# A change to a kernel

A Trainium2 kernel in raw Bass. Each change is traced through the code before it is run; then its result is given, and at the end why.

## The inputs

From the reference program:

~~~python
kernel_name = 'mk_seq_postln_d1_jaxref_r4_a4c088'
~~~

The reference program's inputs, by name, type and shape:

~~~text
L0_attn_hidden_states: float32 [2, 2048, 256]
L0_attn_w_qkv: float32 [1024, 256]
L0_attn_w_gated: float32 [512, 256]
L0_attn_w_proj: float32 [256, 512]
L0_attn_decay: float32 [8]
L0_ffn_w_gate: float32 [704, 256]
L0_ffn_w_up: float32 [704, 256]
L0_ffn_w_down: float32 [256, 704]
~~~

## The kernel

This version passes the check below. Parts that the changes do not touch are left out, as marked.

~~~python
from contextlib import ExitStack
import numpy as np
import concourse.bass as bass
from concourse import mybir
from concourse.alu_op_type import AluOpType as ALU
F32 = mybir.dt.float32
BF16 = mybir.dt.bfloat16
F32R = mybir.dt.float32r
U32 = mybir.dt.uint32
I32 = mybir.dt.int32
ACT = mybir.ActivationFunctionType
AX = mybir.AxisListType
P = 128
BATCH, SEQ, DM = 2, 2048, 256
QK, VD, HEADS = 256, 512, 8
DQ, DV = QK // HEADS, VD // HEADS
FF = 704
BLOCK = 16
KC = DM // P
CHUNKS = SEQ // P
TILES = BATCH * CHUNKS
PAIRS = QK // 2
GROUPS = 2
PER = HEADS // GROUPS
WIN = 2 * QK + 2 * VD
BANK = 512
GU = 2 * FF
GU_TILES = GU // P
VC = VD // P
FC = -(-FF // P)
F_AT = [min(P * c, FF - P) for c in range(FC)]
F_OLD = FC * P - FF
EPS = 1e-5
FP4_MAX, SCALE_MIN = 6.0, 1e-12
TIE_DOWN = 1.0 + 2.0 ** -22
EXPONENT = 0x7F800000
ROUNDER_BY, ROUNDER_FROM = 0.75 * 2.0 ** 22, 1.125 * 2.0 ** 22
FP4_STEPS = 5
RSQRT_GUESS = 0x5F3759DF
POW_STEPS = 2 + P.bit_length() - 1
POW_PITCH = 264
LOOP_FROM, LOOP_TO = 3, TILES // 2 - 1
PIECES = 2 * (LOOP_TO - LOOP_FROM)
W4 = GU_TILES * DM + KC * FF
PIECE = W4 // PIECES
assert PIECE * PIECES == W4 and PIECE % BLOCK == 0
NORMS = HEADS + 1
ZEROED = 6
LAST_PAIR = 4
NORM_STEPS = 14
def slot(h):
    return 2 * (h % PER) + h // PER
def retention_ffn(nc, x_tok, x_feat, w_in, w_proj, w_gu, w_down, decay, tables, eye, pow_dram, out):
    with ExitStack() as ctx:
        def sb(name, shape, dt=F32):
            return ctx.enter_context(nc.sbuf_tensor(name, shape, dt))
        def psum(name, shape):
            return ctx.enter_context(nc.psum_tensor(name, shape, F32))
        def sem(name):
            return ctx.enter_context(nc.semaphore(name))
        proj = psum("proj", [P, 3, BANK])
        turn = psum("turn", [P, BANK])
        score = psum("score", [P, 2, BANK])
        mixed = psum("mixed", [P, BANK])
        upd_y = psum("upd_y", [P, GROUPS * DV + DM])
        upd = upd_y[:, 0:GROUPS * DV].rearrange("p (g v) -> p g v", v=DV)
        y = upd_y[:, GROUPS * DV:]
        ident = sb("ident", [P, P])
        win_hi = sb("win_hi", [P, KC, WIN], F32R)
        win_lo = sb("win_lo", [P, KC, WIN], F32R)
        w4 = sb("w4", [P, W4])
        wgu_hi = sb("wgu_hi", [P, KC, GU], F32R)
        wgu_lo = sb("wgu_lo", [P, KC, GU], F32R)
        powers = sb("powers", [HEADS, POW_PITCH])
        dcol = sb("dcol", [HEADS, 1])
        dq = sb("dq", [P, GROUPS, P])
        inv_count = sb("inv_count", [P, NORMS])
        shared = sb("shared", [P, 7 * HEADS * P])
        def views(buffer, *shapes):
            parts, at = [], 0
            for shape in shapes:
                size = int(np.prod(shape))
                axes = "abc"[:len(shape)]
                dims = dict(zip(axes, shape))
                flat = buffer[:, at:at + size]
                parts.append(flat if len(shape) == 1 else flat.rearrange(f"p ({' '.join(axes)}) -> p {' '.join(axes)}", **dims))
                at += size
            return parts
        rot, vs, gate, gated, state_bd, ret, dmask = views(
            shared, (2, 2 * QK), (2, VD), (2, VD), (2, VD), (2, GROUPS, PER * DV), (HEADS, P), (HEADS, P))
        xf = sb("xf", [P, 2, KC, P])
        x_hi = sb("x_hi", [P, 2, KC, P], F32R)
        x_lo = sb("x_lo", [P, 2, KC, P], F32R)
        xt = sb("xt", [P, 2, DM])
        tab = sb("tab", [P, 2, 2, PAIRS])
        qk = sb("qk", [P, 2, 2, PAIRS])
        qk_cos = sb("qk_cos", [P, 2, 2, PAIRS])
        qk_sin = sb("qk_sin", [P, 2, 2, PAIRS])
        qkT = sb("qkT", [P, 2 * GROUPS, P])
        qdT = sb("qdT", [P, GROUPS, P])
# ... lines 101 to 118 left out
        resid = sb("resid", [P, 2, DM])
        x1 = sb("x1", [P, TILES, DM])
        def quantiser(name, cols, bufs, unit=None, rounder=None):
            unit = sb(name + "_unit", [P, bufs, cols]) if unit is None else unit
            rounder = sb(name + "_rounder", [P, bufs, cols]) if rounder is None else rounder
            return {"amax": sb(name + "_amax", [P, cols // BLOCK]), "inv": sb(name + "_inv", [P, cols // BLOCK]),
                    "scale": sb(name + "_scale", [P, bufs, cols // BLOCK]),
# ... lines 126 to 129 left out
        w_fp4 = quantiser("w", PIECE, 1)
        x_fp4 = quantiser("x", DM, 2)
        x_steps = sb("x_steps", [P, TILES, DM], BF16)
        x_scales = sb("x_scales", [P, TILES, DM // BLOCK])
        to_state = 2 * (2 * QK + 3 * VD)
        silu, h, hq, resid2, y_out, _, h_unit, h_rounder, xqT = views(
# ... lines 136 to 182 left out
        w4_down = w4[:, GU_TILES * DM:W4].rearrange("p (r k) -> p r k", k=FF)
        raw, wproj = views(x1[:].rearrange("p t k -> p (t k)"), (KC, WIN), (VC, DM))
        GU_COLS = [(BANK * j, min(BANK, GU - BANK * j)) for j in range(3)]
        G1 = FF - BANK
        U1 = BANK - G1
        GU_GROUPS = [(c, r, min(4, GU_TILES - r)) for c in range(KC) for r in range(0, GU_TILES, 4)]
        W_GROUPS = len(GU_GROUPS) + FC // 2
        W_FIRST = 3
# ... lines 191 to 193 left out
        def need(eng, s, value):
            if not (isinstance(value, int) and value <= 0):
                eng.wait_ge(s, value)
        def both_loops(eng, body, ffn_body, finish, turn_weights=None):
            first, last = 2 * LOOP_FROM, 2 * LOOP_TO
            for n in range(-2, first):
                body(n, n % 2, None)
            with eng.Fori(LOOP_FROM, LOOP_TO) as i:
                for b in range(2):
                    body(2 * i + b, b, 2 * i + b - first)
            for n in range(last, TILES):
                body(n, n % 2, None)
                if turn_weights is not None:
                    for group in range(W_FIRST) if n < TILES - 1 else range(W_FIRST, W_GROUPS):
                        turn_weights(group)
            ffn_body(-2, 0)
            ffn_body(-1, 1)
            for n in range(first):
                finish(n)
                ffn_body(n, n % 2)
            finish(first)
            with eng.Fori(LOOP_FROM, LOOP_TO) as i:
                for b in range(2):
                    ffn_body(2 * i + b, b)
            for n in range(last, TILES + 5):
                ffn_body(n, n % 2)
        def valid(n):
            return not isinstance(n, int) or 0 <= n < TILES
        def in_turn(n):
            return valid(n) and valid(n + 2)
        def carried(n):
            return valid(n) and valid(n + BATCH)
        def loads(n, b):
            return 16 * ((n - b) // 2 + 1) if isinstance(n, int) else 8 * (n - b) + 16
        block = ctx.enter_context(nc.Block())
        @block.sync
        def _(sp):
            def load_xf(c, b):
                n = 2 * c + b
                need(sp, x_hi_ready, n - 1)
                need(sp, x_lo_ready, n - 1)
                sp.dma_start(xf[:, b], xf_dram[c, b]).then_inc(ld_xf[b], 16)
            def load_xt(c, b):
                need(sp, resid_done, 2 * c + b - 1)
                sp.dma_start(xt[:, b], xt_dram[c, b]).then_inc(ld_xt[b], 16)
            def load_tab(c):
                need(sp, cos_done, 2 * c)
                need(sp, sin_done, 2 * c)
                sp.dma_start(tab[:], tab_dram[c]).then_inc(ld_tab, 16)
            load_xf(0, 0)
            sp.dma_start(dcol[:], decay.rearrange("(h a) -> h a", a=1)).then_inc(ld_decay, 16)
            load_xf(0, 1)
            load_tab(0)
            sp.dma_start(ident[:], eye).then_inc(ld_const, 16)
            sp.wait_ge(pow_step, POW_STEPS)
            sp.dma_start(pow_dram, powers[:].unsqueeze(1).to_broadcast([HEADS, P, POW_PITCH])).then_inc(pow_saved, 16)
            load_xf(1, 0)
            load_xf(1, 1)
            sp.wait_ge(pow_saved, 16)
            for g in range(GROUPS):
                src = bass.AP(tensor=pow_dram.tensor, offset=g * PER * P * POW_PITCH + P,
                             ap=[[POW_PITCH - 1, P], [P * POW_PITCH, PER], [1, P]])
                sp.dma_start(dmask[:].rearrange("p (j g) t -> p j g t", g=GROUPS)[:, :, g, :], src).then_inc(ld_mask, 16)
            for j in range(PER):
                src = bass.AP(tensor=pow_dram.tensor, offset=j * P * POW_PITCH + P + 1,
                             ap=[[0, DQ], [PER * P * POW_PITCH, GROUPS], [1, P]])
                sp.dma_start(dq[DQ * j:DQ * (j + 1)], src).then_inc(ld_mask, 16)
            for b in range(2):
                load_xt(0, b)
            sp.dma_start(wproj[:], w_proj.rearrange("(c p) n -> p c n", p=P)).then_inc(ld_proj, 16)
            sp.dma_start(w4_gu, w_gu.rearrange("(r p) k -> p r k", p=P)).then_inc(ld_w4, 16)
            sp.dma_start(w4_down, w_down.rearrange("(r p) k -> p r k", p=P)).then_inc(ld_w4, 16)
            load_tab(1)
            with sp.Fori(1, CHUNKS - 1) as c:
                load_xf(c + 1, 0)
                load_xf(c + 1, 1)
                load_xt(c, 0)
                load_tab(c + 1)
                load_xt(c, 1)
            for b in range(2):
                load_xt(CHUNKS - 1, b)
            def store(c, b):
                sp.wait_ge(out_ready, 2 * c + b + 1)
                sp.dma_start(out_dram[c, b], y_out[:, b]).then_inc(stored[b], 16)
            with sp.Fori(0, CHUNKS) as c:
                for b in range(2):
                    store(c, b)
            for b in range(2):
                sp.wait_ge(stored[b], 16 * CHUNKS)
        @block.scalar
        def _(act):
# ... lines 285 to 287 left out
            def split_x(n, b):
                act.wait_ge(ld_xf[b], loads(n, b))
                need(act, g_done, n - 1)
                act.activation(x_hi[:, b], xf[:, b], ACT.Copy).then_inc(x_hi_ready, 1)
            def copy_gatedT(n):
                act.wait_ge(gated_turned, n + 1)
                need(act, y_done, n)
                need(act, gatedT_lo_ready, n)
                act.activation(gatedT_hi[:], turn[:], ACT.Copy)
                act.activation(gatedT[:], turn[:], ACT.Copy).then_inc(gatedT_ready, 1)
            def copy_last_gatedT(n):
                act.wait_ge(gated_turned, n + 1)
                act.wait_ge(y_done, n)
                act.activation(gatedT_hi[:], turn[:], ACT.Copy).then_inc(gatedT_ready, 1)
            def copy_qk(n):
                act.wait_ge(qk_done, n + 1)
                need(act, cos_done, n)
                need(act, sin_done, n)
                act.activation(qk[:].rearrange("p a b j -> p (a b j)"), proj[:, 0], ACT.Copy).then_inc(qk_copied, 1)
            def make_rounder(q, n, b):
                act.wait_ge(q["step"], FP4_STEPS * (n + 1))
                act.activation(q["rounder"][:, b], q["rounder"][:, b], ACT.Copy, bias=ROUNDER_FROM, scale=ROUNDER_BY).then_inc(q["rounder_ready"], 1)
            def copy_qkT(n):
                act.wait_ge(turned, n + 1)
                need(act, scores_done, n)
                need(act, qd_ready, n)
                act.activation(qkT[:].rearrange("p c t -> p (c t)"), turn[:], ACT.Copy).then_inc(qkT_ready, 1)
            def copy_v(n, b):
                act.wait_ge(v_done, n + 1)
                need(act, upd_done, n - 1)
                act.activation(vs[:, b], proj[:, 1], ACT.Copy).then_inc(v_copied, 1)
            def open_gate(n, b):
                act.wait_ge(g_done, n + 1)
                need(act, gated_ready, n - 1)
                act.activation(gate[:, b], proj[:, 2], ACT.Silu).then_inc(gate_ready, 1)
            def normalise_heads(n):
                act.wait_ge(joint_ready, n + 1)
                need(act, gated_ready, n)
                for k in range(HEADS):
                    cols = slice(DV * k, DV * (k + 1))
                    last = act.activation(normed[:, cols], mixed[:, cols], ACT.Identity, bias=shift[:, k:k + 1], scale=rstd[:, k:k + 1])
                last.then_inc(normed_done, 1)
            def scale_state(n, b):
                need(act, state_summed, n)
                if isinstance(n, int) and n == 0:
                    act.wait_ge(zeroed, ZEROED)
                    act.wait_ge(ld_mask, 16 * (GROUPS + PER))
# ... lines 335 to 337 left out
            def norm_x1(n, b):
                act.wait_ge(joint_ready, n + 3)
                act.activation(x1[:, n], resid[:, b], ACT.Identity, bias=shift[:, HEADS:NORMS], scale=rstd[:, HEADS:NORMS]).then_inc(x1_ready, 1)
            def place_state(n, b):
                act.wait_ge(state_summed, n + 1)
                act.wait_ge(out_done, n + 1)
                for j in range(PER):
                    rows = slice(DQ * j, DQ * (j + 1))
                    last = act.activation(state_bd[rows, b, :, DV * j:DV * (j + 1)], state[rows, b], ACT.Copy)
                last.then_inc(state_placed, 1)
            def body(n, b, piece):
                if in_turn(n - 2):
                    copy_gatedT(n - 2)
                if valid(n + 1):
                    copy_qk(n + 1)
                if valid(n + 2) and not (isinstance(n, int) and n < 0):
                    split_x(n + 2, b)
                if valid(n + 1):
                    copy_v(n + 1, 1 - b)
                if valid(n):
                    copy_qkT(n)
                if valid(n - 1):
                    normalise_heads(n - 1)
                if valid(n - 3):
                    norm_x1(n - 3, 1 - b)
                if carried(n):
                    scale_state(n, b)
                if carried(n - 1):
                    place_state(n - 1, 1 - b)
                if valid(n + 1):
                    open_gate(n + 1, 1 - b)
                if valid(n - 4):
                    make_rounder(x_fp4, n - 4, b)
                if piece is not None:
                    make_rounder(w_fp4, piece, 0)
                if isinstance(n, int) and n == 0:
                    act.wait_ge(ld_proj, 16)
                    act.activation(wproj_hi[:], wproj, ACT.Copy).then_inc(wproj_hi_ready, 1)
# ... lines 376 to 381 left out
            def turn_weights(group):
# ... lines 383 to 388 left out
                src = proj[:, group % 3]
                old = DM if c + 2 == FC else BANK
                act.activation(wdown_hi[:, c:c + 2].rearrange("p c n -> p (c n)")[:, 0:old], src[:, 0:old], ACT.Copy).then_inc(w_hi_ready, 1)
                if old < BANK:
                    act.activation(wdown_hi[F_OLD:P, c + 1], src[F_OLD:P, old:BANK], ACT.Copy).then_inc(w_hi_ready, 1)
            def split_xq(n, b):
                act.wait_ge(xT_done, n + 1)
                need(act, gu_done[2], n - 1)
                need(act, xq_lo_ready, n)
                act.activation(xq_hi[:, b].rearrange("p c t -> p (c t)"), turn[:, 0:DM], ACT.Copy)
                act.activation(xqT, turn[:, 0:DM], ACT.Copy).then_inc(xq_hi_ready, 1)
            def open_ffn(n, part):
                act.wait_ge(gu_done[part], n + 1)
                need(act, h_done[1], n)
                cols = (0, BANK) if part == 0 else (BANK, FF)
                act.activation(silu[:, cols[0]:cols[1]], proj[:, part, 0:cols[1] - cols[0]], ACT.Silu).then_inc(silu_done[part], 1)
            def split_h(n, b):
                act.wait_ge(hT_done, n + 1)
                need(act, z_done, n - 1)
                act.activation(hT_hi[:, b, 0:BANK], score[:, 0], ACT.Copy)
                act.activation(hT_hi[:, b, BANK:], score[:, 1, 0:FC * P - BANK], ACT.Copy).then_inc(hT_hi_ready, 1)
            def norm_out(n, b):
                act.wait_ge(pair_ready, n + 4 - b)
                need(act, stored[b], loads(n, b) - 16)
                act.activation(y_out[:, b], resid2[:, b], ACT.Identity, bias=pair["shift"][:, b:b + 1], scale=pair["rstd"][:, b:b + 1]).then_inc(out_ready, 1)
            def norm_last_x1(n, b):
                act.wait_ge(pair_ready, 2)
                act.activation(x1[:, n], resid[:, b], ACT.Identity, bias=pair["shift"][:, b:b + 1], scale=pair["rstd"][:, b:b + 1]).then_inc(x1_ready, 1)
            def ffn_body(n, b):
                if valid(n):
                    open_ffn(n, 0)
                if valid(n + 1):
                    split_xq(n + 1, 1 - b)
                if valid(n - 3):
                    split_h(n - 3, 1 - b)
                if valid(n):
                    open_ffn(n, 1)
                if valid(n - 1):
                    make_rounder(h_fp4, n - 1, 1 - b)
                if valid(n - 5) and b == 0:
                    norm_out(n - 6, 0)
                    norm_out(n - 5, 1)
                if isinstance(n, int) and n == LAST_PAIR:
                    for tile in (TILES - 2, TILES - 1):
                        norm_last_x1(tile, tile % 2)
            def finish(n):
                if n == 0:
                    copy_gatedT(TILES - 2)
                elif n == 1:
                    normalise_heads(TILES - 1)
                    norm_x1(TILES - 3, (TILES - 3) % 2)
                    make_rounder(x_fp4, TILES - 4, 0)
                elif n == 2:
                    copy_last_gatedT(TILES - 1)
                elif n == 3:
                    make_rounder(x_fp4, TILES - 3, 1)
                elif n == 6:
                    for tile in (TILES - 2, TILES - 1):
                        make_rounder(x_fp4, tile, tile % 2)
            both_loops(act, body, ffn_body, finish, turn_weights)
        @block.vector
        def _(dve):
            dve.memset(powers[:], 0.0).then_inc(zeroed, 1)
            dve.memset(state[:], 0.0).then_inc(zeroed, 1)
            dve.memset(state_bd[:], 0.0).then_inc(zeroed, 1)
            dve.memset(stats[:], 1.0).then_inc(zeroed, 1)
            dve.memset(inv_count[:, 0:HEADS], 1.0 / DV).then_inc(zeroed, 1)
            dve.memset(inv_count[:, HEADS:NORMS], 1.0 / DM).then_inc(zeroed, 1)
            dve.wait_ge(zeroed, ZEROED)
            dve.memset(powers[:, P:P + 1], 1.0).then_inc(pow_step, 1)
            dve.wait_ge(ld_decay, 16)
            dve.tensor_copy(powers[:, P + 1:P + 2], dcol[:]).then_inc(pow_step, 1)
            m, steps = 1, 2
            while m < P:
                dve.wait_ge(pow_step, steps)
                dve.tensor_scalar(powers[:, P + 1 + m:P + 1 + 2 * m], powers[:, P + 1:P + 1 + m], powers[:, P + m:P + m + 1],
                                  None, ALU.mult).then_inc(pow_step, 1)
                m, steps = 2 * m, steps + 1
            def rotate_cos(n, b):
                dve.wait_ge(qk_copied, n + 1)
                dve.wait_ge(ld_tab, loads(n, b))
                need(dve, rot_ready, n)
                dve.tensor_tensor(qk_cos[:], qk[:], tab[:, 0].unsqueeze(2).to_broadcast([P, 2, 2, PAIRS]), ALU.mult).then_inc(cos_done, 1)
            def rotate_sum(n, b):
                dve.wait_ge(cos_done, n + 1)
                dve.wait_ge(sin_done, n + 1)
                need(dve, turned, n - 1)
                need(dve, kd_ready, n - 1)
                half = rot[:, b].rearrange("p (w h o e) -> p w h o e", w=2, h=HEADS, o=2)
                part = lambda t, o: t[:, :, o].rearrange("p w (h e) -> p w h e", h=HEADS)
                dve.tensor_tensor(half[:, :, :, 0], part(qk_cos, 0), part(qk_sin, 1), ALU.subtract)
                dve.tensor_tensor(half[:, :, :, 1], part(qk_cos, 1), part(qk_sin, 0), ALU.add).then_inc(rot_ready, 1)
            def decay_scores(n):
                dve.wait_ge(scores_done, n + 1)
                if isinstance(n, int) and n == 0:
                    dve.wait_ge(ld_mask, 16 * (GROUPS + PER))
                need(dve, out_done, n)
                dve.tensor_tensor(ret[:].rearrange("p h t -> p (h t)"), score[:].rearrange("p a t -> p (a t)"),
                                  dmask[:].rearrange("p h t -> p (h t)"), ALU.mult).then_inc(ret_ready, 1)
            def add_resid(n, b):
                dve.wait_ge(y_done, n + 1)
                dve.wait_ge(ld_xt[b], loads(n, b))
                need(dve, x1_ready, n - 1)
                dve.tensor_tensor(resid[:, b], y, xt[:, b], ALU.add).then_inc(resid_done, 1)
            def resid_stats(n, b):
                dve.wait_ge(resid_done, n + 1)
                dve.bn_stats(stats[:, HEADS], resid[:, b]).then_inc(resid_stats_done, 1)
            def head_stats(n):
                dve.wait_ge(out_done, n + 1)
                for k in range(HEADS):
                    last = dve.bn_stats(stats[:, k], mixed[:, DV * k:DV * (k + 1)])
                last.then_inc(head_stats_done, 1)
            def sum_state(n, b):
                dve.wait_ge(upd_done, n + 1)
                dve.wait_ge(state_scaled, n + 1)
                need(dve, state_placed, n - 1)
                dve.tensor_tensor(state[:, b], state_s[:], upd, ALU.add).then_inc(state_summed, 1)
            def mean_sums(st, t, step):
                dve.tensor_tensor(t["msum"][:], st[:, :, 1], st[:, :, 4], ALU.add)
                dve.tensor_tensor(t["mdif"][:], st[:, :, 1], st[:, :, 4], ALU.subtract)
                dve.tensor_tensor(t["m2"][:], st[:, :, 2], st[:, :, 5], ALU.add).then_inc(step, 1)
            def mean_parts(counts, t, step, done):
                dve.wait_ge(step, done + 1)
                dve.tensor_scalar(t["mean"][:], t["msum"][:], 0.5, None, ALU.mult)
                dve.scalar_tensor_tensor(t["rsq"][:], t["mdif"][:], 0.25, t["mdif"][:], ALU.mult, ALU.mult)
                dve.tensor_tensor(t["m2"][:], t["m2"][:], counts, ALU.mult).then_inc(step, 1)
            def variance(t, step, done):
                dve.wait_ge(step, done + 2)
                dve.scalar_tensor_tensor(t["var"][:], t["rsq"][:], EPS, t["m2"][:], ALU.add, ALU.add).then_inc(step, 1)
            def guess_shift(t, step, done):
                dve.wait_ge(step, done + 3)
                dve.tensor_scalar(t["rstd"][:].bitcast(U32), t["var"][:].bitcast(U32), 1, None, ALU.logical_shift_right).then_inc(step, 1)
            def guess(t, step, done):
                dve.wait_ge(step, done + 4)
                dve.tensor_scalar(t["rstd"][:].bitcast(I32), t["rstd"][:].bitcast(I32), -1.0, float(RSQRT_GUESS), ALU.mult, ALU.add).then_inc(step, 1)
            def newton_square(k, t, step, done):
                dve.wait_ge(step, done + 3 * k + 5)
                dve.tensor_tensor(t["rsq"][:], t["rstd"][:], t["rstd"][:], ALU.mult).then_inc(step, 1)
            def newton_product(k, t, step, done):
                dve.wait_ge(step, done + 3 * k + 6)
                dve.scalar_tensor_tensor(t["rsq"][:], t["rsq"][:], -0.5, t["var"][:], ALU.mult, ALU.mult).then_inc(step, 1)
            def newton_update(k, t, step, done):
                dve.wait_ge(step, done + 3 * k + 7)
                dve.scalar_tensor_tensor(t["rstd"][:], t["rsq"][:], 1.5, t["rstd"][:], ALU.add, ALU.mult).then_inc(step, 1)
            def newton(k, t, step, done):
                newton_square(k, t, step, done)
                newton_product(k, t, step, done)
                newton_update(k, t, step, done)
            joint = {"msum": msum, "mdif": mdif, "m2": m2, "mean": mean, "var": var, "rstd": rstd, "rsq": rsq}
            def joint_free(n):
                if valid(n):
                    dve.wait_ge(head_stats_done, n + 1)
                if valid(n - 2):
                    dve.wait_ge(resid_stats_done, n - 1)
                need(dve, normed_done, n if valid(n) else TILES)
                need(dve, x1_ready, n - 2)
            def joint_shift(n):
                dve.wait_ge(joint_step, NORM_STEPS * (n + 1))
                dve.scalar_tensor_tensor(shift[:], mean[:], -1.0, rstd[:], ALU.mult, ALU.mult).then_inc(joint_ready, 1)
            def block_max(q, src, n):
                dve.tensor_reduce(q["amax"][:], over_blocks(src), AX.X, ALU.max, apply_absolute_value=True).then_inc(q["step"], 1)
            def block_scale(q, n, scale):
                need(dve, q["ready"], n + 1 - q["bufs"])
                dve.wait_ge(q["step"], FP4_STEPS * n + 1)
                dve.tensor_scalar(scale, q["amax"][:], 1.0 / FP4_MAX, SCALE_MIN, ALU.mult, ALU.max)
                dve.tensor_scalar(q["inv"][:], q["amax"][:], TIE_DOWN / FP4_MAX, SCALE_MIN * TIE_DOWN, ALU.mult, ALU.max).then_inc(q["step"], 1)
            def block_inverse(q, n):
                dve.wait_ge(q["step"], FP4_STEPS * n + 2)
                dve.reciprocal(q["inv"][:], q["inv"][:]).then_inc(q["step"], 1)
            def block_unit(q, src, n, b):
                dve.wait_ge(q["step"], FP4_STEPS * n + 3)
                dve.tensor_tensor(over_blocks(q["unit"][:, b]), over_blocks(src), spread(q["inv"][:]), ALU.mult).then_inc(q["step"], 1)
            def block_exponent(q, n, b):
                dve.wait_ge(q["step"], FP4_STEPS * n + 4)
                dve.tensor_scalar(q["rounder"][:, b].bitcast(U32), q["unit"][:, b].bitcast(U32), EXPONENT, None, ALU.bitwise_and).then_inc(q["step"], 1)
            def body(n, b, piece):
                heads, x, w = valid(n - 1), valid(n - 4), piece is not None
                w_src = w4[:, bass.ds(piece * PIECE, PIECE)] if w else None
                t = (joint, joint_step, NORM_STEPS * (n - 1))
                if heads:
                    head_stats(n - 1)
                joined = heads or valid(n - 3)
                if joined:
                    joint_free(n - 1)
                    mean_sums(stats, joint, joint_step)
                    mean_parts(inv_count[:], *t)
                    variance(*t)
                if x:
                    block_scale(x_fp4, n - 4, x_scales[:, n - 4])
                if joined:
                    guess_shift(*t)
                    guess(*t)
                if x:
                    block_inverse(x_fp4, n - 4)
                if joined:
                    for k in range(3):
                        newton(k, *t)
                    joint_shift(n - 1)
                if carried(n - 1):
                    sum_state(n - 1, 1 - b)
                if valid(n + 1):
                    rotate_cos(n + 1, 1 - b)
                    rotate_sum(n + 1, 1 - b)
                if x:
                    block_unit(x_fp4, x1[:, n - 4], n - 4, b)
                if valid(n):
                    decay_scores(n)
                if x:
                    block_exponent(x_fp4, n - 4, b)
                if w:
                    block_max(w_fp4, w_src, piece)
                if valid(n - 3) and valid(n):
                    dve.wait_ge(x1_ready, n - 2)
                if valid(n - 2) and valid(n):
                    add_resid(n - 2, b)
                if w:
                    block_scale(w_fp4, piece, w_fp4["scale"][:, 0])
                if valid(n - 3) and valid(n):
                    block_max(x_fp4, x1[:, n - 3], n - 3)
                if w:
                    block_inverse(w_fp4, piece)
                if valid(n - 2) and valid(n):
                    resid_stats(n - 2, b)
                if w:
                    block_unit(w_fp4, w_src, piece, 0)
                    block_exponent(w_fp4, piece, 0)
                if isinstance(n, int) and n == 0:
                    dve.wait_ge(wproj_hi_ready, 1)
                    dve.tensor_tensor(wproj_lo[:], wproj, wproj_hi[:].bitcast(F32), ALU.subtract).then_inc(wproj_lo_ready, 1)
                if isinstance(n, int) and n == 2 * LOOP_FROM - 1:
                    dve.wait_ge(ld_w4, 32)
            for j in range(WIN // BANK):
# ... lines 621 to 623 left out
            def turn_weights(group):
# ... lines 625 to 632 left out
                src = proj[:, group % 3]
                old = DM if c + 2 == FC else BANK
                flat = lambda t: t[:, c:c + 2].rearrange("p c n -> p (c n)")[:, 0:old]
                last = dve.tensor_tensor(flat(wdown_lo), src[:, 0:old], flat(wdown_hi).bitcast(F32), ALU.subtract)
# ... lines 637 to 641 left out
            def split_h0(n, b):
                dve.wait_ge(hT_hi_ready, n + 1)
                need(dve, z_done, n - 1)
                dve.tensor_tensor(hT_lo[:, b, 0:BANK], score[:, 0], hT_hi[:, b, 0:BANK].bitcast(F32), ALU.subtract)
            def split_h1(n, b):
                dve.tensor_tensor(hT_lo[:, b, BANK:], score[:, 1, 0:FC * P - BANK], hT_hi[:, b, BANK:].bitcast(F32),
                                  ALU.subtract).then_inc(hT_lo_ready, 1)
            def add_out(n, b):
                dve.wait_ge(z_done, n + 1)
                if isinstance(n, int) and n == 0:
                    dve.wait_ge(x1_ready, TILES)
                need(dve, out_ready, n - 1)
                dve.tensor_tensor(resid2[:, b], mixed[:, 0:DM], x1[:, n], ALU.add).then_inc(resid2_done, 1)
            def out_stats(n, b):
                dve.wait_ge(resid2_done, n + 1)
                dve.bn_stats(stats2[:, b], resid2[:, b]).then_inc(stats2_done, 1)
            def last_stats(n, b):
                dve.wait_ge(resid_done, n + 1)
                dve.bn_stats(stats2[:, b], resid[:, b]).then_inc(stats2_done, 1)
            def pair_step_of(n):
                return pair, pair_step, NORM_STEPS // 2 * (n + 1)
            def pair_free(n):
                dve.wait_ge(stats2_done, n + 3)
                need(dve, out_ready, n - 1)
            def pair_shift(n):
                dve.wait_ge(pair_step, NORM_STEPS // 2 * (n + 3))
                dve.scalar_tensor_tensor(pair["shift"][:], pair["mean"][:], -1.0, pair["rstd"][:], ALU.mult, ALU.mult).then_inc(pair_ready, 2)
            def gate_up0(n):
                dve.wait_ge(silu_done[1], n + 1)
                dve.wait_ge(gu_done[1], n + 1)
                need(dve, h_fp4["step"], FP4_STEPS * n)
                dve.tensor_tensor(h[:, 0:U1], proj[:, 1, G1:BANK], silu[:, 0:U1], ALU.mult).then_inc(h_done[0], 1)
            def gate_up1(n):
                dve.wait_ge(gu_done[2], n + 1)
                dve.tensor_tensor(h[:, U1:FF], proj[:, 2, 0:FF - U1], silu[:, U1:FF], ALU.mult).then_inc(h_done[1], 1)
            def apply_gate(n, b):
                dve.wait_ge(normed_done, n + 1)
                dve.wait_ge(gate_ready, n + 1)
                dve.tensor_tensor(gated[:, b], normed[:], gate[:, b], ALU.mult).then_inc(gated_ready, 1)
            def split_gated(n):
                dve.wait_ge(gatedT_ready, n + 1)
                dve.tensor_tensor(gatedT_lo[:], turn[:], gatedT_hi[:].bitcast(F32), ALU.subtract).then_inc(gatedT_lo_ready, 1)
            def round_x1(n, b):
                dve.wait_ge(x_fp4["rounder_ready"], n + 1)
                dve.tensor_tensor(x_fp4["unit"][:, b], x_fp4["unit"][:, b], x_fp4["rounder"][:, b], ALU.add).then_inc(x_fp4["rounded"], 1)
                dve.wait_ge(x_fp4["rounded"], n + 1)
                dve.tensor_tensor(x_steps[:, n], x_fp4["unit"][:, b], x_fp4["rounder"][:, b], ALU.subtract).then_inc(x_fp4["ready"], 1)
            def max_x1(n):
                dve.wait_ge(x1_ready, n + 1)
                block_max(x_fp4, x1[:, n], n)
            def ffn_body(n, b):
                last_pair = isinstance(n, int) and n == LAST_PAIR
                out, quant, norm = valid(n - 5), valid(n - 1), last_pair or (valid(n - 5) and b == 0)
                x = {2: TILES - 3, LAST_PAIR + 1: TILES - 2}.get(n) if isinstance(n, int) else None
                if norm:
                    pair_step_at = pair_step_of(n - 5)
                early = norm or (out and not quant)
                if last_pair:
                    add_resid(TILES - 1, 1)
                elif early:
                    add_out(n - 5, 1 - b)
                if valid(n - 3) and not quant:
                    split_h0(n - 3, 1 - b)
                    split_h1(n - 3, 1 - b)
                if quant:
                    for done in h_done:
                        dve.wait_ge(done, n)
                    block_max(h_fp4, h[:], n - 1)
                if x is not None:
                    max_x1(x)
                if last_pair:
                    last_stats(TILES - 1, 1)
                elif norm:
                    out_stats(n - 5, 1 - b)
                if quant:
                    block_scale(h_fp4, n - 1, h_fp4["scale"][:, 1 - b])
                if x is not None:
                    block_scale(x_fp4, x, x_scales[:, x])
                if norm:
                    pair_free(n - 5)
                    mean_sums(stats2, pair, pair_step)
                if quant:
                    block_inverse(h_fp4, n - 1)
                if x is not None:
                    block_inverse(x_fp4, x)
                if norm:
                    mean_parts(inv_count[:, HEADS:NORMS].to_broadcast([P, 2]), *pair_step_at)
                if out and not early:
                    add_out(n - 5, 1 - b)
                if quant:
                    block_unit(h_fp4, h[:], n - 1, 1 - b)
                if x is not None:
                    block_unit(x_fp4, x1[:, x], x, x % 2)
                if norm:
                    variance(*pair_step_at)
                elif out:
                    out_stats(n - 5, 1 - b)
                if quant:
                    block_exponent(h_fp4, n - 1, 1 - b)
                if x is not None:
                    block_exponent(x_fp4, x, x % 2)
                if norm:
                    guess_shift(*pair_step_at)
                    guess(*pair_step_at)
                    newton_square(0, *pair_step_at)
                if valid(n):
                    gate_up0(n)
                if norm:
                    newton_product(0, *pair_step_at)
                if valid(n):
                    gate_up1(n)
                if norm:
                    newton_update(0, *pair_step_at)
                if valid(n - 3) and quant:
                    split_h0(n - 3, 1 - b)
                if norm:
                    newton_square(1, *pair_step_at)
                if valid(n - 3) and quant:
                    split_h1(n - 3, 1 - b)
                if norm:
                    newton_product(1, *pair_step_at)
                    newton_update(1, *pair_step_at)
                    newton(2, *pair_step_at)
                    pair_shift(n - 5)
            def finish(n):
                if n == 0:
                    body(TILES, 0, None)
                elif n == 1:
                    apply_gate(TILES - 1, (TILES - 1) % 2)
                elif n == 2:
                    add_resid(TILES - 2, 0)
                    round_x1(TILES - 4, 0)
                    split_gated(TILES - 1)
                elif n == 3:
                    last_stats(TILES - 2, 0)
                elif n == 4:
                    round_x1(TILES - 3, 1)
                elif n == 6:
                    tile, b = TILES - 1, (TILES - 1) % 2
                    max_x1(tile)
                    block_scale(x_fp4, tile, x_scales[:, tile])
                    block_inverse(x_fp4, tile)
                    block_unit(x_fp4, x1[:, tile], tile, b)
                    block_exponent(x_fp4, tile, b)
            both_loops(dve, body, ffn_body, finish, turn_weights)
        @block.gpsimd
        def _(pool):
            def rotate_sin(n, b):
                pool.wait_ge(qk_copied, n + 1)
                pool.wait_ge(ld_tab, loads(n, b))
                need(pool, rot_ready, n)
                for w in range(2):
                    last = pool.tensor_tensor(qk_sin[:, w], qk[:, w], tab[:, 1, w].unsqueeze(1).to_broadcast([P, 2, PAIRS]), ALU.mult)
                last.then_inc(sin_done, 1)
            def decay_k(n, b):
                pool.wait_ge(rot_ready, n + 1)
                need(pool, upd_done, n)
                weight = dmask[:, :, P - 1].rearrange("p (j g) -> p g j", g=GROUPS)
                for g in range(GROUPS):
                    last = pool.tensor_tensor(kd[:, P * g:P * (g + 1)].rearrange("p (j d) -> p j d", d=DQ),
                                              rot[:, b, QK + P * g:QK + P * (g + 1)].rearrange("p (j d) -> p j d", d=DQ),
                                              weight[:, g].unsqueeze(2).to_broadcast([P, PER, DQ]), ALU.mult)
                last.then_inc(kd_ready, 1)
            def decay_q(n):
                pool.wait_ge(qkT_ready, n + 1)
                if isinstance(n, int) and n == 0:
                    pool.wait_ge(ld_mask, 16 * (GROUPS + PER))
                need(pool, out_done, n)
                pool.tensor_tensor(qdT[:], qkT[:, 0:GROUPS], dq[:], ALU.mult).then_inc(qd_ready, 1)
            def split_gated(n):
                pool.wait_ge(gatedT_ready, n + 1)
                need(pool, y_done, n)
                pool.tensor_tensor(gatedT_lo[:], gatedT[:], gatedT_hi[:].bitcast(F32), ALU.subtract).then_inc(gatedT_lo_ready, 1)
            def apply_gate(n, b):
                pool.wait_ge(normed_done, n + 1)
                pool.wait_ge(gate_ready, n + 1)
                need(pool, gated_turned, n - 1)
                pool.tensor_tensor(gated[:, b], normed[:], gate[:, b], ALU.mult).then_inc(gated_ready, 1)
            def round_fp4(q, n, b):
                pool.wait_ge(q["rounder_ready"], n + 1)
                pool.tensor_tensor(q["unit"][:, b], q["unit"][:, b], q["rounder"][:, b], ALU.add).then_inc(q["rounded"], 1)
                pool.wait_ge(q["rounded"], 2 * n + 1)
                pool.tensor_tensor(q["unit"][:, b], q["unit"][:, b], q["rounder"][:, b], ALU.subtract).then_inc(q["rounded"], 1)
            def rescale(q, dst, n, b):
                pool.wait_ge(q["rounded"], 2 * n + 2)
                pool.tensor_tensor(over_blocks(dst), over_blocks(q["unit"][:, b]), spread(q["scale"][:, b]), ALU.mult).then_inc(q["ready"], 1)
            def round_x1(n, b):
                pool.wait_ge(x_fp4["rounder_ready"], n + 1)
                pool.tensor_tensor(x_fp4["unit"][:, b], x_fp4["unit"][:, b], x_fp4["rounder"][:, b], ALU.add).then_inc(x_fp4["rounded"], 1)
                pool.wait_ge(x_fp4["rounded"], n + 1)
                pool.tensor_tensor(x_steps[:, n], x_fp4["unit"][:, b], x_fp4["rounder"][:, b], ALU.subtract).then_inc(x_fp4["ready"], 1)
            def split_x(n, b):
                pool.wait_ge(x_hi_ready, n + 1)
                need(pool, g_done, n - 1)
                pool.tensor_tensor(x_lo[:, b], xf[:, b], x_hi[:, b].bitcast(F32), ALU.subtract).then_inc(x_lo_ready, 1)
            def round_w4(piece):
                round_fp4(w_fp4, piece, 0)
                rescale(w_fp4, w4[:, bass.ds(piece * PIECE, PIECE)], piece, 0)
            def body(n, b, piece):
                if valid(n + 1):
                    rotate_sin(n + 1, 1 - b)
                if in_turn(n - 2):
                    split_gated(n - 2)
                if valid(n):
                    decay_q(n)
                if valid(n + 2) and not (isinstance(n, int) and n < 0):
                    split_x(n + 2, b)
                if valid(n - 1):
                    apply_gate(n - 1, 1 - b)
                if carried(n):
                    decay_k(n, b)
                if valid(n - 4):
                    round_x1(n - 4, b)
                if piece is not None:
                    round_w4(piece)
            split_x(0, 0)
            split_x(1, 1)
            def rescale_x(n, b):
                pool.wait_ge(x_fp4["ready"], n + 1)
                need(pool, xT_done, n - 1)
                pool.tensor_tensor(over_blocks(xq[:, b]), over_blocks(x_steps[:, n]), spread(x_scales[:, n]), ALU.mult).then_inc(xq_ready, 1)
            def split_xq(n, b):
                pool.wait_ge(xq_hi_ready, n + 1)
                need(pool, gu_done[2], n - 1)
                pool.tensor_tensor(xq_lo[:, b].rearrange("p c t -> p (c t)"), xqT,
                                   xq_hi[:, b].rearrange("p c t -> p (c t)").bitcast(F32), ALU.subtract).then_inc(xq_lo_ready, 1)
            def ffn_body(n, b):
                if valid(n + 2):
                    rescale_x(n + 2, b)
                if valid(n + 1):
                    split_xq(n + 1, 1 - b)
                if valid(n - 1):
                    round_fp4(h_fp4, n - 1, 1 - b)
                    need(pool, hT_done, n - 2)
                    rescale(h_fp4, hq[:, 1 - b], n - 1, 1 - b)
            def finish(n):
                if n == 0:
                    split_gated(TILES - 2)
                elif n == 6:
                    for tile in (TILES - 2, TILES - 1):
                        round_x1(tile, tile % 2)
            both_loops(pool, body, ffn_body, finish)
        @block.tensor
        def _(pe):
            def accumulate(dst, parts):
                for k, (lhs, rhs) in enumerate(parts):
                    last = pe.matmul(dst, lhs, rhs, start=k == 0, stop=k == len(parts) - 1)
                return last
            def wide(dst, lhs_hi, lhs_lo, rhs_hi, rhs_lo, cols):
                return accumulate(dst, [(lhs[:, c], rhs[:, c, cols]) for lhs, rhs in
                                        ((lhs_hi, rhs_hi), (lhs_hi, rhs_lo), (lhs_lo, rhs_hi)) for c in range(KC)])
            def project(n, b, part, done):
                if isinstance(n, int) and n == 0:
                    pe.wait_ge(win_lo_ready, part + 1)
                wide(proj[:, part], x_hi[:, b], x_lo[:, b], win_hi, win_lo, slice(BANK * part, BANK * (part + 1))).then_inc(done, 1)
            def project_qk(n, b):
                pe.wait_ge(x_lo_ready, n + 1)
                need(pe, qk_copied, n)
                project(n, b, 0, qk_done)
            def project_v(n, b):
                need(pe, v_copied, n)
                project(n, b, 1, v_done)
            def project_gate(n, b):
                need(pe, gate_ready, n)
                project(n, b, 2, g_done)
            def turn_qk(n, b):
                pe.wait_ge(rot_ready, n + 1)
                need(pe, gatedT_ready, n - 1)
                for m in range(2 * GROUPS):
                    last = pe.transpose(turn[:, P * m:P * (m + 1)], rot[:, b, P * m:P * (m + 1)], ident[:])
                last.then_inc(turned, 1)
            def scores(n):
                pe.wait_ge(qkT_ready, n + 1)
                need(pe, ret_ready, n)
                for turn_no, j in enumerate((0, 2, 1, 3)):
                    if turn_no >= 2:
                        pe.wait_ge(rowtile_done, 2 * n + turn_no - 1)
                    rows = slice(DQ * j, DQ * (j + 1))
                    for g in range(GROUPS):
                        at = slot(PER * g + j) % 4
                        last = pe.matmul(score[:, j // 2, P * at:P * (at + 1)], qkT[rows, GROUPS + g], qkT[rows, g],
                                         start=True, stop=True)
                    if turn_no < 2:
                        last.then_inc(rowtile_done, 1)
                last.then_inc(scores_done, 1)
            def mix(n, b):
                pe.wait_ge(qd_ready, n + 1)
                need(pe, state_placed, n - 1)
                need(pe, normed_done, n)
                for g in range(GROUPS):
                    pe.matmul(mixed[:, PER * DV * g:PER * DV * (g + 1)], qdT[:, g], state_bd[:, b, g],
                              start=g == 0, stop=False, skip_group_check=True)
# ... lines 934 to 949 left out
            def turn_gated(n, b):
                pe.wait_ge(gated_ready, n + 1)
                if isinstance(n, int) and n >= TILES - 2:
                    pe.wait_ge(xq_hi_ready, 1 if n == TILES - 2 else 3)
                for c in range(VC):
                    last = pe.transpose(turn[:, P * c:P * (c + 1)], gated[:, b, P * c:P * (c + 1)], ident[:])
                last.then_inc(gated_turned, 1)
            def project_out(n):
                pe.wait_ge(gatedT_lo_ready, n + 1)
                if isinstance(n, int) and n == 0:
                    pe.wait_ge(wproj_lo_ready, 1)
                need(pe, resid_done, n)
                pe.wait_ge(state_summed, n + 2 if not isinstance(n, int) else min(n + 2, TILES - BATCH))
                accumulate(y, [(t[:, P * c:P * (c + 1)], w[:, c]) for t, w in
                               ((gatedT_hi, wproj_hi), (gatedT_hi, wproj_lo), (gatedT_lo, wproj_hi)) for c in range(VC)]).then_inc(y_done, 1)
            def body(n, b, piece):
                if in_turn(n - 2):
                    turn_gated(n - 2, b)
                if valid(n + 1):
                    project_qk(n + 1, 1 - b)
                if valid(n + 1):
                    project_v(n + 1, 1 - b)
                if valid(n):
                    turn_qk(n, b)
                if valid(n + 1):
                    project_gate(n + 1, 1 - b)
                if valid(n):
                    scores(n)
                if valid(n - 2) and valid(n):
                    project_out(n - 2)
                if valid(n):
                    mix(n, b)
                if carried(n):
                    update(n, b)
            pe.wait_ge(ld_const, 16)
            def turn_weights(group):
# ... lines 986 to 990 left out
                if group < len(GU_GROUPS):
                    c, r, count = GU_GROUPS[group]
                    for m in range(count):
                        last = pe.transpose(proj[:, group % 3, P * m:P * (m + 1)], w4_gu[:, r + m, P * c:P * (c + 1)], ident[:])
                else:
                    c = 2 * (group - len(GU_GROUPS))
                    for m in range(2):
# ... lines 998 to 1001 left out
            def gate_up(n, b, j):
                lo, width = GU_COLS[j]
                if j == 0:
                    pe.wait_ge(xq_lo_ready, n + 1)
                    if isinstance(n, int) and n == 0:
                        pe.wait_ge(w_lo_ready, W_GROUPS)
                need(pe, silu_done[0] if j == 0 else h_done[0] if j == 1 else h_done[1], n)
                wide(proj[:, j, 0:width], xq_hi[:, b], xq_lo[:, b], wgu_hi, wgu_lo, slice(lo, lo + width)).then_inc(gu_done[j], 1)
            def turn_h(n, b):
                pe.wait_ge(h_fp4["ready"], n + 1)
                need(pe, hT_lo_ready, n)
                for c in range(FC):
                    last = pe.transpose(score[:, c // 4, P * (c % 4):P * (c % 4 + 1)], hq[:, b, F_AT[c]:F_AT[c] + P], ident[:])
                last.then_inc(hT_done, 1)
            def turn_xq(n, b):
                pe.wait_ge(xq_ready, n + 1)
                if isinstance(n, int) and n in (0, 1, 3):
                    pe.wait_ge(*{0: (qkT_ready, TILES), 1: (gatedT_ready, TILES - 1), 3: (gatedT_lo_ready, TILES)}[n])
                need(pe, xq_hi_ready, n)
# ... lines 1021 to 1023 left out
            def down(n, b):
                pe.wait_ge(hT_lo_ready, n + 1)
                need(pe, resid2_done, n)
                accumulate(mixed[:, 0:DM], [(t[:, b, P * c:P * (c + 1)], w[:, c]) for t, w in
                                            ((hT_hi, wdown_hi), (hT_hi, wdown_lo), (hT_lo, wdown_hi)) for c in range(FC)]).then_inc(z_done, 1)
            def ffn_body(n, b):
                if valid(n):
                    gate_up(n, b, 0)
                if valid(n + 1):
                    turn_xq(n + 1, 1 - b)
                if valid(n - 3):
                    turn_h(n - 3, 1 - b)
                if valid(n):
                    gate_up(n, b, 1)
                    gate_up(n, b, 2)
                if valid(n - 4):
                    down(n - 4, b)
            def finish(n):
                if n == 0:
                    turn_gated(TILES - 2, 0)
                elif n == 1:
                    project_out(TILES - 2)
                elif n == 2:
                    turn_gated(TILES - 1, 1)
                elif n == 3:
                    project_out(TILES - 1)
            both_loops(pe, body, ffn_body, finish, turn_weights)
def xpos_tables():
# ... lines 1052 to 1054 left out
    inv_freq = (1.0 / 10000.0 ** (pair / PAIRS)).astype(np.float32)
    angle = (pos[:, None] * inv_freq[None, :]).astype(np.float64)
    scale = scale_vec[None, :] ** (pos[:, None].astype(np.float64) / 512.0)
    by = (scale * DQ ** -0.5, 1.0 / scale)
    return np.stack([np.stack([f(angle) * s for s in by], 1) for f in (np.cos, np.sin)], 1).astype(np.float32)
def kernel(L0_attn_hidden_states, L0_attn_w_qkv, L0_attn_w_gated, L0_attn_w_proj, L0_attn_decay,
# ... lines 1061 to 1079 left out
    args = [nc.dram_tensor(f"in_{k}", v.shape, F32, kind="ExternalInput").ap() for k, v in ins.items()]
    pow_dram = nc.dram_tensor("pow_dram", (HEADS, P, POW_PITCH), F32, kind="Internal").ap()
    out = nc.dram_tensor("out", x.shape, F32, kind="ExternalOutput").ap()
# ... lines 1083 to 1086 left out
~~~

## The check

Each version is built for the chip and then run in the instruction-level simulator with its race detector on. The run must end, and the outputs must be finite and agree with the reference within bounds. A version can fail by a data race, a semaphore race, a deadlock, NaN or inf, wrong values, a read of memory that it has not written, or a refusal by the build. The simulator fills memory that was never written with NaN and refuses most reads of bytes that still belong to an earlier tile. The race detector takes semaphore waits and drains, with what follows from them, as order. Queue order serves between TensorE's matmuls and transposes, except in the row-tile case below; on another engine it does not order a compute instruction's write after an earlier compute instruction's read, whatever the distance. It also counts as data races, when nothing orders them, two engines on one PSUM bank and 32-partition quadrant, reads included; two matmuls from different row tiles of one tiling mode into one bank and quadrant; and two Pool instructions in which different Q7 cores both read or both write the same 16 partitions, the cores being counted from each operand's start partition. A wait on an engine's compute instruction covers its earlier compute instructions. Most reads of SBUF or PSUM bytes last written under another tensor's name are refused, padding included.

## Change 1, to the kernel above

~~~diff
--- before.py
+++ after.py
@@ -783,6 +783,7 @@
                     block_inverse(x_fp4, tile)
                     block_unit(x_fp4, x1[:, tile], tile, b)
                     block_exponent(x_fp4, tile, b)
+                    round_x1(TILES - 2, 0)
             both_loops(dve, body, ffn_body, finish, turn_weights)
         @block.gpsimd
         def _(pool):
@@ -878,8 +879,7 @@
                 if n == 0:
                     split_gated(TILES - 2)
                 elif n == 6:
-                    for tile in (TILES - 2, TILES - 1):
-                        round_x1(tile, tile % 2)
+                    round_x1(TILES - 1, 1)
             both_loops(pool, body, ffn_body, finish)
         @block.tensor
         def _(pe):
~~~

### Trace

1. Hunk 1 (VectorE `finish`, `n == 6`): appends `round_x1(TILES - 2, 0)`, i.e. tile 30, after tile 31's `block_exponent`. It touches `x_fp4` unit and rounder slot 0, `x_steps[:, 30]`, and semaphores `rounder_ready`, `rounded`, `ready`. Hunk 2 (Pool `finish`, `n == 6`): the loop over tiles 30 and 31 becomes `round_x1(TILES - 1, 1)`, i.e. tile 31, slot 1, same semaphores.

2. Who rounds which tile: Pool `body` runs n = -2..31 with `valid(n - 4)`, so tiles 0..27 (first 0, middle e.g. 13, last 27). VectorE takes tile 28 at `finish(2)` and 29 at `finish(4)`. After the change VectorE takes 30 and Pool 31. All 32 tiles are rounded once, and the totals stay `rounded` = 32, `ready` = 32.

3. Operands: VectorE `tensor_tensor` over SBUF fp32 with an output to `x_steps` in BF16. The VectorE `round_x1` already has this form for tiles 28 and 29. Slot 0 matches 30 % 2, slot 1 matches 31 % 2. Every operand starts at partition 0 and none is in PSUM. Nothing illegal appears.

4. Can it hang? VectorE waits `rounder_ready` >= 31. ScalarE's `finish(6)` issues `make_rounder(x_fp4, 30, 0)`, which waits `step` >= 155. VectorE's `ffn_body(5)` produced that through x = `TILES - 2`. ScalarE then waits `step` >= 160, produced by `block_exponent(x_fp4, 31, 1)`, ahead of the new call in the VectorE queue. Pool needs `rounder_ready` >= 32, then `rounded` >= 32, which arrives from both adds. No cycle forms.

5. Data in the slots: VectorE's add of tile 30 uses unit[0] and rounder[0]; Pool's uses unit[1] and rounder[1]. `x_steps[:, 30]` and `x_steps[:, 31]` are disjoint. The rounder written by ScalarE in slot 0 is covered by `rounder_ready` >= 31. The two engines share no bytes here.

6. Semaphore `rounded` before the tail: tiles 0..27 give 28 from Pool. VectorE's tile 28 add makes 29 and its wait is `n + 1` = 29; tile 29 makes 30 with wait 30. Is any later add able to meet these? Tile 30's rounder requires `step` >= 155, whose tile 30 chain follows VectorE's own wait for 30. So no later increment can arrive early.

7. Same semaphore after the change, starting at 30. VectorE: `dve.wait_ge(x_fp4["rounder_ready"], 31)`, add with `.then_inc(x_fp4["rounded"], 1)`, `dve.wait_ge(x_fp4["rounded"], 31)`, subtract. Pool: `pool.wait_ge(x_fp4["rounder_ready"], 32)`, add with `then_inc(rounded)`, wait `rounded` >= 32, subtract. Does anything hold Pool's add of tile 31 behind VectorE's add of tile 30? Pool's condition reaches back through ScalarE's `make_rounder(31)` to `step` = 160, that is to `block_exponent` of tile 31. VectorE's tile 30 add is issued after that instruction, so the chain does not include it. Formerly both adds sat on Pool, with the tile 30 wait >= 31 between them; removing that call took away this order.

8. Consequence: Pool's tile 31 add may finish first and bring `rounded` to 31. VectorE's wait for 31 then passes on Pool's increment while its own add is unfinished, and the subtract may read stale unit[0]. The Trainium skill says that same-engine read-after-write on VectorE is not made safe by its drain, so the wait was needed. In a usual timing, VectorE's add comes early because `rounder_ready` = 31 is available during tile 31's chain, whereas Pool must still wait for ScalarE. The value may therefore be right, yet the two increments remain unordered against a wait for 31.

9. Is `ready` affected likewise? Both subtracts increment it, from 30 to 32, unordered. `rescale_x(30)` waits for 31 at `ffn_body(28)`. By then Pool has waited on many h-quantiser rounders, which depend on later VectorE `step` increments and so cover VectorE's subtract. Earlier waits (9 upward to 30) are already met. This closes.

10. Weighing: shapes, slots, liveness and `ready` hold. The `rounded` >= 31 wait on VectorE can be met by either engine's increment on the code's ordering, whatever the timing of a particular run. An ordering-based detector should report that as a semaphore race, ahead of any wrong value. The left-out lines concern other functions; the quantiser's hidden part does not alter these printed waits, given distinct semaphores.

Verdict before the run: it fails with a semaphore race (chance of passing: 6 in 100).

### Result

The version failed with a semaphore race.

~~~text
SemaphoreRace: Pool (I-2904) increments semaphore 106:x_rounded from 31 to 32 and is not ordered after DVE (I-2093)'s wait for it >= 31, which can be met by DVE (I-2091) (incremented it to 31) and also by this update: on hardware the wait may pass after either.
~~~

## Trying a fix

Steps 7 and 8 found it: I-2904 is Pool's tile 31 add, taking `x_rounded` from 31 to 32; I-2091 is VectorE's tile 30 add, and I-2093 carries its wait for 31. Waiting for `ready` 31 on Pool orders both of Pool's increments after VectorE's rounding.

~~~diff
--- before.py
+++ after.py
@@ -880,4 +880,5 @@
                     split_gated(TILES - 2)
                 elif n == 6:
+                    pool.wait_ge(x_fp4["ready"], TILES - 1)
                     round_x1(TILES - 1, 1)
             both_loops(pool, body, ffn_body, finish)
~~~

Before this wait `ready` stands at 30, and only VectorE's tile 30 subtract can make it 31. That subtract follows the `rounded` wait for 31, so Pool's add comes after it, and `ready` reaches 31 and 32 in order. VectorE's tile 30 work needs ScalarE's rounder but nothing from Pool's `finish(6)`, so no cycle appears. The remaining risk is a hidden ordering fault in the left-out lines. Chance of passing: 91 in 100.

The patched version passed the check.

The run confirms that one Pool wait clears the race and that no deadlock or second fault follows; the patched version was not run on a chip. The patch cures the fault and keeps the split of tiles 30 and 31. It gives up overlap: Pool's tile 31 add now waits for VectorE's tile 30 subtract too, where a wait for `rounded` at 31 would order the adds alone; that was not tried. "Before this wait `ready` stands at 30" is not fixed: VectorE may already have made it 31.

## Why change 1 failed

An increment that a `>=` wait does not count is safe when it is ordered after that wait or after the increments counted; the race detector reports it when it is ordered after neither and the wait can also be met by it in place of one counted. Before the change Pool's own wait protected these lines. A chip could be harmed: the subtract could read unfinished `unit`, and the Trainium skill's VectorE page says the drain does not make such a read safe. The usual timing likely hides it.

The trace in hindsight. Steps 7 and 8 decided it, and the message confirms the semaphore, both engines and the wait value. Step 8's remark on usual timing is an estimate: the simulated order agrees with it, but says nothing about a chip. Step 9's claim that `ready` is covered by `ffn_body(28)` holds in the printed code, but no run tests it: the first stopped at the fault on `rounded`, and the patched version puts Pool's increment of `ready` after VectorE's. The left-out part of `quantiser` did not matter, since the message names `x_rounded` as its own semaphore.

To carry over. When one of several calls that share a counting semaphore moves to another engine, check for each intermediate wait that every later increment is ordered after it or after the increments it counts, since the old engine's own queue and waits may have been the only order.
